# A change to a kernel

A Trainium2 kernel in raw Bass. Each change is traced through the code before it is run; then its result is given, and at the end why.

## The inputs

From the reference program:

~~~python
kernel_name = 'mk_gnn_preln_d4_gnn_r8_a297b7'
~~~

The reference program's inputs, by name, type and shape:

~~~text
x: float32 [6250, 128]
src: int32 [106250]
dst: int32 [106250]
edge_attr_128: float32 [106250, 128]
edge_attr_64: float32 [106250, 64]
L0_gnn_We: float32 [64, 128]
L0_gnn_be: float32 [128]
L0_gnn_W1: float32 [128, 128]
L0_gnn_b1: float32 [128]
L0_gnn_W2: float32 [128, 128]
L0_gnn_b2: float32 [128]
L0_gnn_gamma: float32 [128]
L0_gnn_beta: float32 [128]
L0_gnn_eps: float32 []
L1_gnn_W: float32 [128, 256]
L1_gnn_b: float32 [128]
L2_gnn_W_l: float32 [128, 128]
L2_gnn_b_l: float32 [128]
L2_gnn_W_r: float32 [128, 128]
L2_gnn_b_r: float32 [128]
L2_gnn_W_e: float32 [128, 128]
L2_gnn_att: float32 [8, 16]
L2_gnn_b_att: float32 [128]
L2_gnn_W1: float32 [128, 512]
L2_gnn_b1: float32 [512]
L2_gnn_W2: float32 [512, 128]
L2_gnn_b2: float32 [128]
L2_gnn_g1: float32 [128]
L2_gnn_be1: float32 [128]
L2_gnn_g2: float32 [128]
L2_gnn_be2: float32 [128]
L3_gnn_W1: float32 [128, 128]
L3_gnn_att_src1: float32 [4, 32]
L3_gnn_att_dst1: float32 [4, 32]
L3_gnn_b1: float32 [128]
L3_gnn_W2: float32 [128, 128]
L3_gnn_att_src2: float32 [1, 128]
L3_gnn_att_dst2: float32 [1, 128]
L3_gnn_b2: float32 [128]
~~~

## The kernel

This version passes the check below. Parts that the changes do not touch are left out, as marked.

~~~python
from collections import namedtuple
from contextlib import ExitStack
import concourse.bass as bass
import concourse.mybir as mybir
import numpy as np
F32 = mybir.dt.float32
I32 = mybir.dt.int32
ALU = mybir.AluOpType
ACT = mybir.ActivationFunctionType
AX = mybir.AxisListType.X
DVE = mybir.EngineType.DVE
SP = mybir.EngineType.SP
P = 128
D = 128
N = 6250
E = 106250
TPG = 4
GE = TPG * P
# ... lines 19 to 35 left out
AROUND = 16
# ... lines 37 to 50 left out
class At:
    def __init__(self, i, base, unroll=UNROLL):
        self.i, self.base, self.unroll = i, base, unroll
    def back(self, k):
        return At(self.i, self.base - k, self.unroll)
    def times(self, n, add=0):
        c = n * self.base + add
        return c if self.i is None else self.i * (n * self.unroll) + c
    def uses(self, slots, n=1):
        c = n * (self.base // slots + 1)
        return c if self.i is None else self.i * (n * (self.unroll // slots)) + c
    def nth(self, j=1, n=1):
        c = n * (self.base // 2) + j
        return c if self.i is None else self.i * n + c
    def slot(self, slots):
        return self.base % slots
    def exists(self):
        return self.i is not None or 0 <= self.base < G
    def batch(self):
        c = self.base // BATCH
        return c if self.i is None else self.i * (self.unroll // BATCH) + c
    def half(self):
        return self.base // BATCH % 2
    def closes(self, place):
        return self.exists() and self.base % BATCH == place
def within(nc, i, low, high):
    return nc.s_assert_within(i, low, high, skip_runtime_bounds_check_because="the loop's own bounds")
def sweep(nc, eng, first, steady, steady_end, last, emit):
    rounds = (steady_end + 1 - steady) // UNROLL
    for s in range(first, steady):
        emit(At(None, s))
    with eng.Fori(0, rounds) as i:
        i = within(nc, i, 0, rounds - 1)
        for j in range(UNROLL):
            emit(At(i, steady + j))
    for s in range(steady + rounds * UNROLL, last + 1):
        emit(At(None, s))
def sweep16(nc, eng, last, emit, first=AROUND):
    rounds = (G - first) // AROUND
    for t in range(first):
        emit(At(None, t, AROUND))
    with eng.Fori(0, rounds) as i:
        i = within(nc, i, 0, rounds - 1)
        for j in range(AROUND):
            emit(At(i, first + j, AROUND))
    for t in range(G, last + 1):
        emit(At(None, t, AROUND))
def chunk_of(t, off):
    n = t.base - off
    c = At(t.i, n // STEPS - BEHIND, AROUND // STEPS)
# ... lines 101 to 114 left out
def chunks(nc, eng, stages):
# ... lines 116 to 119 left out
    together(At(None, 0, 2))
    together(At(None, 1, 2), At(None, 2, 2))
    rounds = (CH - 3) // 2
    with eng.Fori(0, rounds) as i:
        i = within(nc, i, 0, rounds - 1)
        together(At(i, 3, 2), At(i, 4, 2))
def skewed(nc, eng, parts, stages):
    order = sorted(stages, key=lambda stage: (stage[1], -stage[0]))
# ... lines 128 to 133 left out
    for n in range(first):
        together(At(None, n, 2))
    with eng.Fori(0, rounds) as i:
        i = within(nc, i, 0, rounds - 1)
        together(At(i, first, 2))
        together(At(i, first + 1, 2))
    for n in range(first + 2 * rounds, CH + parts - 1):
        together(At(None, n, 2))
def wait_past(eng, sem, at, n, add):
    v = at.times(n, add)
    if at.i is not None or v > 0:
        eng.wait_ge(sem, v)
# ... lines 146 to 200 left out
        last = pe.transpose(out(b), source(b), ident[0:rows, 0:rows])
    return last
def piece(b):
    return slice(b * P, (b + 1) * P)
def node_phase(nc, name, ctx):
    def tile(part, shape, dt=F32):
        return ctx.enter_context(nc.sbuf_tensor(f"{name}_{part}", shape, dt))[:]
    return tile
def first_phase(nc, io, sb):
# ... lines 210 to 213 left out
    loads = [
# ... lines 215 to 219 left out
        (sb.L0_We, io.L0_We), (sb.L0_W1, io.L0_W1), (sb.L0_W2, io.L0_W2),
# ... lines 221 to 235 left out
        def tile(name, shape, dt=F32):
            return ctx.enter_context(nc.sbuf_tensor(f"setup_{name}", shape, dt))[:]
# ... lines 238 to 240 left out
        before = tile("before", [P, T], I32)
# ... lines 242 to 260 left out
        psum = sb.psum
        norm = LayerNorm(tile, "ln", s.ln, s.root)
        h = tile("h", [P, 2, TPG, D])
        bank = [psum[:, 6 + k, :] for k in range(2)]
# ... lines 265 to 406 left out
def edge_sweep(nc, io, sb, layer, narrow):
    W, WINDOWS = (NARROW, 1) if narrow else (P, TPG)
    AHEAD = 4 if narrow else 2
    H = {0: 0, 1: 1, 2: 8, 3: 4, 4: 1}[layer]
    soft = layer >= 2
    attr = {0: io.ea64T, 2: io.ea128T}.get(layer)
# ... lines 413 to 418 left out
    names = "onehot distance edge_term term_read relued scattered window_copied window_T order".split()
    if soft:
        names += ("onehotT_psum onehotT leaky logits logits_lane running lanes maxima_psum factor_log factor "
                  "factor_psum factor_copied shifted weights message").split()
    keeps = narrow and layer == 0
    s = sems(nc, phase, *names, "rel", gathered=8, attr=AHEAD, dst_rows=AHEAD, starts=AHEAD, onehot_out=8)
    rows_read = s.message if soft else s.term_read if layer == 0 else s.scattered
    with ExitStack() as ctx:
        def tile(name, shape, dt=F32):
            return ctx.enter_context(nc.sbuf_tensor(f"{phase}_{name}", shape, dt))[:]
        rel = sb.rel_group
        rows = tile("rows", [P, 8, TPG, width])
        onehot = tile("onehot", [P, 8, TPG, W])
        window = tile("window", [W, WINDOWS, D + H])
        if attr is not None:
            attrs = tile("attrs", [attr.shape[0], AHEAD, GE])
# ... lines 435 to 437 left out
        if layer == 2:
            distance = tile("distance", [P, TPG, W])
            one = tile("one", [P, 1])
            growth = tile("growth", [H, 2])
            relued = tile("relued", [P, 2, TPG, D])
        if soft:
            onehotT = tile("onehotT", [W, 2, GE])
            dst_rows = tile("dst_rows", [W, AHEAD, WINDOWS, dst_width])
            starts = tile("seg_starts", [H, AHEAD, GE + 1])
# ... lines 447 to 454 left out
        TERMS = 2 if narrow else 1
        term_bank = [sb.psum[:, k % TERMS, :] for k in range(2)]
# ... lines 457 to 465 left out
        with nc.Block() as block:
            @block.sync
            def _(sp):
                def store_onehot(g):
                    sp.wait_ge(s.onehot, g.times(1, 1))
                    sp.dma_start(io.onehots[bass.ds(g.times(1), 1)].rearrange("a p n -> (a p) n"),
                                 onehot[:, g.slot(8)].rearrange("p t w -> p (t w)")).then_inc(s.onehot_out[g.slot(8)], 16)
                def load(g):
# ... lines 474 to 476 left out
                    if layer != 1:
                        wait_past(sp, s.edge_term, g, 1, 1 - AHEAD)
                    if attr is not None:
                        sp.dma_start(attrs[:, g.slot(AHEAD), :], attr[:, bass.ds(g.times(GE), GE)]).then_inc(s.attr[g.slot(AHEAD)], 16)
                    if soft:
# ... lines 482 to 484 left out
                        for t in range(WINDOWS):
                            sp.dma_start(dst_rows[:, g.slot(AHEAD), t, :], dst_table[bass.ds(at[t], W), :]).then_inc(s.dst_rows[g.slot(AHEAD)], 16)
                        wait_past(sp, s.lanes, g, 1, 1 - AHEAD)
                        sp.dma_start(starts[:, g.slot(AHEAD), :],
                                     io.starts[0:1, bass.ds(g.times(GE), GE + 1)].rearrange("a n -> (a n)").partition_broadcast(H)).then_inc(s.starts[g.slot(AHEAD)], 16)
# ... lines 490 to 492 left out
                if keeps:
                    for g in range(G - 3, G):
                        store_onehot(At(None, g))
# ... lines 496 to 507 left out
            def _(act):
                def step(t):
                    g = t
                    if g.exists() and soft:
                        act.wait_ge(s.onehotT_psum, g.times(1, 1))
                        wait_past(act, s.edge_term, g, 1, -1)
                        act.activation(onehotT[:, g.slot(2)], onehotT_bank, ACT.Copy).then_inc(s.onehotT, 1)
                    g = t.back(3)
                    if g.exists() and soft:
                        act.wait_ge(s.shifted, g.times(1, 1))
                        wait_past(act, s.scattered, g, 1, -1)
                        act.activation(message[:, g.slot(2), :, D:D + H], shifted[:, g.slot(2)], ACT.Exp).then_inc(s.weights, 1)
                    g = t.back(4)
                    if g.exists():
                        act.wait_ge(s.scattered, g.times(1, 1))
# ... lines 523 to 525 left out
                    if g.exists() and layer == 0:
                        act.wait_ge(s.term_read, g.times(1, 1))
                        wait_past(act, s.scattered, g, 1, -1)
                        act.activation(message[:, g.slot(2)], term[:, g.slot(2)], ACT.Relu).then_inc(s.relued, 1)
# ... lines 530 to 535 left out
                    g = At(t.i, t.base + 1)
                    if g.exists() and layer == 2:
                        if g.base == 0:
                            act.wait_ge(s.order, FIRST)
                        wait_past(act, s.onehot, g, 1, 0)
                        wait_past(act, s.scattered, g, 1, -7)
# ... lines 542 to 547 left out
                        act.activation(onehot[:, g.slot(8)], distance, ACT.Relu, scale=-1.0, bias=one).then_inc(s.onehot, 1)
# ... lines 549 to 560 left out
                    if g.exists() and layer == 2:
                        act.wait_ge(s.edge_term, g.times(1, 1))
                        wait_past(act, s.term_read, g, 1, -1)
                        act.activation(relued[:, g.slot(2)].rearrange("p t n -> p (t n)"), term_bank[g.slot(2)], ACT.Relu, scale=0.8).then_inc(s.relued, 1)
# ... lines 565 to 568 left out
            def _(pe):
                def step(t):
# ... lines 571 to 578 left out
                    if g.exists() and soft:
                        pe.wait_ge(s.onehot, g.times(1, 1))
                        wait_past(pe, s.onehotT, g, 1, 0)
                        settle(pe)
                        for k in range(TPG):
                            last = pe.transpose(onehotT_bank[:, piece(k)], onehot[:, g.slot(8), k], sb.ident)
                        last.then_inc(s.onehotT_psum, 1)
                    g = t.back(4)
                    if g.exists():
                        wait_past(pe, s.window_copied, g, 1, 0)
                        pe.wait_ge(s.onehot, g.times(1, 1))
                        if soft:
                            pe.wait_ge(s.message, g.times(1, 1))
                        elif layer == 0:
                            pe.wait_ge(s.relued, g.times(1, 1))
                        else:
                            pe.wait_ge(s.gathered[g.slot(8)], g.uses(8, 16 * TPG))
                        for k in range(TPG):
                            what = rows[:, g.slot(8), k, :] if layer == 1 else message[:, g.slot(2), k, :]
                            last = pe.matmul(window_bank[:, 0 if narrow else k, :], onehot[:, g.slot(8), k], what,
                                             start=not narrow or k == 0, stop=not narrow or k == TPG - 1)
                        last.then_inc(s.scattered, 1)
                    g = t
                    if g.exists() and layer != 1:
                        wait_past(pe, s.term_read, g, 1, 1 - TERMS)
                        if attr is not None:
                            pe.wait_ge(s.attr[g.slot(AHEAD)], g.uses(AHEAD, 16))
                        if layer == 2:
                            pe.wait_ge(s.gathered[g.slot(8)], g.uses(8, 16 * TPG))
                        if soft:
                            pe.wait_ge(s.dst_rows[g.slot(AHEAD)], g.uses(AHEAD, 16 * WINDOWS))
                            pe.wait_ge(s.onehotT, g.times(1, 1))
                        for k in range(TPG):
                            out = term_bank[g.slot(2)][:, k * TERM:(k + 1) * TERM]
                            if attr is not None:
                                last = pe.matmul(out, attrs[:, g.slot(AHEAD), piece(k)], sb.L0_We if layer == 0 else sb.L2_We,
# ... lines 615 to 617 left out
                            if soft:
                                last = pe.matmul(out, onehotT[:, g.slot(2), piece(k)],
                                                 dst_rows[:, g.slot(AHEAD), 0 if narrow else k, dst_width - TERM:dst_width],
                                                 start=attr is None, stop=True)
                        last.then_inc(s.edge_term, 1)
# ... lines 623 to 647 left out
            def _(v):
# ... lines 649 to 669 left out
                def step(t):
# ... lines 671 to 691 left out
                    def onehots(g):
                        wait_past(v, s.scattered, g, 1, -7)
                        if keeps and g.base >= 8:
                            v.wait_ge(s.onehot_out[g.slot(8)], g.back(8).uses(8, 16))
                        v.tensor_tensor(onehot[:, g.slot(8)], sb.iota[:, 0:W].unsqueeze(1).broadcast_to([P, TPG, W]),
                                        rel[:, bass.ds(g.times(TPG), TPG)].unsqueeze(2).broadcast_to([P, TPG, W]), ALU.is_equal).then_inc(s.onehot, 1)
                    g = t.back(3)
                    if g.exists() and soft:
                        v.wait_ge(s.factor_psum, g.times(1, 1))
                        wait_past(v, s.weights, g, 1, -1)
                        v.tensor_tensor(shifted[:, g.slot(2)], logits[:, g.slot(2)], maxima_bank.rearrange("p (t h) -> p t h", t=TPG),
                                        ALU.subtract).then_inc(s.shifted, 1)
                    if At(t.i, t.base + 1).exists() and layer != 2:
                        onehots(At(t.i, t.base + 1))
# ... lines 706 to 709 left out
                    if g.exists() and layer == 0:
                        v.wait_ge(s.edge_term, g.times(1, 1))
                        v.wait_ge(s.gathered[g.slot(8)], g.uses(8, 16 * TPG))
                        wait_past(v, s.relued, g, 1, -1)
                        v.tensor_tensor(term[:, g.slot(2)], term_bank[g.slot(2)].rearrange("p (t n) -> p t n", t=TPG), rows[:, g.slot(8)], ALU.add).then_inc(s.term_read, 1)
                    if g.exists() and soft and layer != 2:
                        v.wait_ge(s.edge_term, g.times(1, 1))
                        v.wait_ge(s.gathered[g.slot(8)], g.uses(8, 16 * TPG))
                        wait_past(v, s.logits, g, 1, 0)
                        v.tensor_tensor(linear, term_bank[g.slot(2)][:, 0:TPG * H].rearrange("p (t h) -> p t h", t=TPG),
                                        rows[:, g.slot(8), :, D:D + H], ALU.add).then_inc(s.term_read, 1)
                    g = t.back(2)
                    if g.exists() and soft:
                        v.wait_ge(s.logits_lane, g.times(1, 1))
                        v.wait_ge(s.starts[g.slot(AHEAD)], g.uses(AHEAD, 16))
                        wait_past(v, s.factor_log, g, 1, 0)
                        before = running[:, 1 - g.slot(2), GE - 1:GE]
                        v.tensor_tensor_scan(running[:, g.slot(2)], starts[:, g.slot(AHEAD), 0:GE], lane_bank[0:H], before,
                                             ALU.add, ALU.max).then_inc(s.running, 1)
                    g = t.back(1)
                    if g.exists() and layer == 2:
                        v.wait_ge(s.relued, g.times(1, 1))
                        wait_past(v, s.logits, g, 1, -1)
                        v.scalar_tensor_tensor(term[:, g.slot(2)], term_bank[g.slot(2)].rearrange("p (t n) -> p t n", t=TPG), 0.2, relued[:, g.slot(2)],
                                               ALU.mult, ALU.add).then_inc(s.term_read, 1)
                    if g.exists() and soft and layer != 2:
                        v.wait_ge(s.term_read, g.times(1, 1))
# ... lines 737 to 739 left out
                    if g.exists() and soft:
                        v.wait_ge(s.running, g.times(1, 1))
                        wait_past(v, s.maxima_psum, g, 1, -1)
                        v.tensor_tensor_scan(maxima[:, g.slot(2), ::-1], starts[:, g.slot(AHEAD), GE:0:-1], running[:, g.slot(2), ::-1],
                                             NEG, ALU.add, ALU.max).then_inc(s.lanes, 1)
                    g = t.back(3)
                    if g.exists() and soft:
                        v.wait_ge(s.weights, g.times(1, 1))
                        wait_past(v, s.scattered, g, 1, -1)
# ... lines 749 to 752 left out
                    if g.exists() and soft and layer != 2:
                        v.wait_ge(s.lanes, g.times(1, 1))
                        wait_past(v, s.factor, g, 1, -1)
                        v.tensor_scalar(factor_log[:, g.slot(2):g.slot(2) + 1], running[:, 1 - g.slot(2), GE - 1:GE], maxima[:, g.slot(2), 0:1], 0.0,
                                        ALU.subtract, ALU.min).then_inc(s.factor_log, 1)
                    g = t.back(1)
                    if g.exists() and layer == 2:
                        v.wait_ge(s.term_read, g.times(1, 1))
                        v.tensor_tensor(term[:, g.slot(2)], term[:, g.slot(2)], sb.L2_att.unsqueeze(1).broadcast_to([P, TPG, D]), ALU.mult).then_inc(s.leaky, 1)
                    if g.exists() and layer == 2:
                        v.wait_ge(s.leaky, g.times(1, 1))
                        wait_past(v, s.shifted, g, 1, -1)
                        v.tensor_reduce(logits[:, g.slot(2)], term[:, g.slot(2)].rearrange("p t (h c) -> p t h c", h=H), AX, ALU.add).then_inc(s.logits, 1)
                if not narrow:
                    v.wait_ge(s.rel, 16)
                sweep(nc, v, -1, 7, G - 2, G + 4, step)
    phase_end(nc, s)
class MlpNodes:
    def __init__(self, nc, io, sb, tile, banks):
        self.io, self.sb = io, sb
        self.up_bank, self.down_bank = banks
        self.s = sems(nc, "nodes0", "scale", "mean_var", "var", "root", "rstd", "bn_scale", "bn_shift", in_=2, up=2, mid=2, down=2, out=2, stats=2)
        self.one_eps = tile("one_eps", [P, 1])
        self.h_in = tile("h_in", [P, 2, CN])
        self.mid = tile("mid", [P, 2, CN])
        self.stat = tile("stat", [P, NCH, 6])
        self.mean_var = tile("mean_var", [P, 2])
        self.std = tile("std", [P, 1])
    def combine(self, v, c):
        k, s = c.slot(2), self.s
        freed(v, s.up, c)
        v.scalar_tensor_tensor(self.h_in[:, k], self.sb.hT[:, chunk_nodes(c)], self.one_eps, self.sb.sums[:, chunk_nodes(c)],
                               ALU.mult, ALU.add).then_inc(s.in_[k], 1)
    def up(self, pe, c, t):
        k, s = c.slot(2), self.s
        pe.wait_ge(s.in_[k], c.nth())
        passed(pe, s.mid, c)
        settle(pe)
        pe.matmul(self.up_bank[:, 0:CN], self.sb.L0_W1, self.h_in[:, k], start=True, stop=True).then_inc(s.up[k], 1)
    def relu(self, act, c, t):
        k, s = c.slot(2), self.s
        act.wait_ge(s.up[k], c.nth())
        freed(act, s.down, c)
        act.activation(self.mid[:, k], self.up_bank[:, 0:CN], ACT.Relu, bias=self.sb.L0_b1).then_inc(s.mid[k], 1)
    def down(self, pe, c, t):
        k, s = c.slot(2), self.s
        pe.wait_ge(s.mid[k], c.nth())
        passed(pe, s.out, c)
        settle(pe)
        pe.matmul(self.down_bank[:, 0:CN], self.sb.L0_W2, self.mid[:, k], start=True, stop=True).then_inc(s.down[k], 1)
    def out(self, act, c, t):
        k, s = c.slot(2), self.s
        act.wait_ge(s.down[k], c.nth())
        act.wait_ge(s.in_[k], c.nth())
        settle(act)
        act.activation(self.sb.sums[:, chunk_nodes(c)], self.down_bank[:, 0:CN], ACT.Identity, bias=self.sb.L0_b2).then_inc(s.out[k], 1)
    def statistics(self, v, c, t):
        k, s = c.slot(2), self.s
        v.wait_ge(s.out[k], c.nth())
        passed(v, s.out, c)
        settle(v)
        v.bn_stats(self.stat[:, bass.ds(c.times(1), 1), :].rearrange("p c s -> p (c s)"), self.sb.sums[:, bass.ds(c.times(SN), SN)]).then_inc(s.stats[k], 1)
    def batch_norm(self, v):
        s, sb = self.s, self.sb
        v.wait_ge(s.stats[0], NCH - NCH // 2)
        v.wait_ge(s.stats[1], NCH // 2)
        v.bn_aggr(self.mean_var, self.stat.rearrange("p c s -> p (c s)")).then_inc(s.mean_var, 1)
        v.wait_ge(s.mean_var, 1)
        v.tensor_scalar(self.std, self.mean_var[:, 1:2], LN_EPS, None, ALU.add).then_inc(s.var, 1)
        v.wait_ge(s.root, 1)
        v.reciprocal(self.std, self.std).then_inc(s.rstd, 1)
        v.wait_ge(s.rstd, 1)
        v.tensor_tensor(sb.bn_scale, self.std, sb.L0_gamma, ALU.mult).then_inc(s.bn_scale, 1)
        v.wait_ge(s.bn_scale, 1)
        v.tensor_tensor(sb.bn_shift, sb.bn_scale, self.mean_var[:, 0:1], ALU.mult).then_inc(s.bn_shift, 1)
        v.wait_ge(s.bn_shift, 1)
        v.tensor_tensor(sb.bn_shift, sb.L0_beta, sb.bn_shift, ALU.subtract).then_inc(s.bn_shift, 1)
    def take_root(self, act):
        act.wait_ge(self.s.var, 1)
        act.activation(self.std, self.std, ACT.Sqrt).then_inc(self.s.root, 1)
# ... lines 833 to 839 stand in the diff
        def tile(name, shape, dt=F32):
# ... lines 841 to 847 stand in the diff
        nodes = MlpNodes(nc, io, sb, tile, [sb.psum[:, k, :] for k in (2, 3)])
        with nc.Block() as block:
            @block.sync
            def _(sp):
# ... lines 852 to 858 stand in the diff
                                 onehot[:, g.slot(8)].rearrange("p t w -> p (t w)")).then_inc(s.onehot_out[g.slot(8)], 16)
                def step(t):
                    if t.back(3).exists():
# ... lines 862 to 867 stand in the diff
            @block.gpsimd
            def _(pool):
                for g in range(G):
                    k = g % AROUND
                    if g >= AROUND:
                        pool.wait_ge(s.term_read, g + 1 - AROUND)
                    for t in range(TPG):
                        pool.indirect_dma_start(rows[:, k, t, :], None, io.table0[0:NCH * CN],
                                                bass.IndirectOffsetOnAxis(sb.sources[:, g * TPG + t:g * TPG + t + 1], 0)).then_inc(s.gathered[k], 16)
            @block.scalar
            def _(act):
                def step(t):
                    g = t.back(1)
                    if g.exists():
                        act.wait_ge(s.term_read, g.times(1, 1))
                        act.activation(term[:, g.slot(4)], term[:, g.slot(4)], ACT.Relu).then_inc(s.relued, 1)
                    node_steps(act, t, (2, nodes.relu), (4, nodes.out))
                sweep16(nc, act, LAST, step, 4 * AROUND)
                nodes.take_root(act)
            @block.tensor
# ... lines 888 to 896 stand in the diff
                    pe.wait_ge(s.onehot, g.times(1, 1))
                    pe.wait_ge(s.relued, g.times(1, 1))
                    wait_past(pe, s.order, g, 1, -1)
                    settle(pe)
# ... lines 901 to 906 stand in the diff
                    if t.back(3).exists():
                        scatter(t.back(3))
                    node_steps(pe, t, (1, nodes.up), (3, nodes.down))
                sweep16(nc, pe, LAST, step, 4 * AROUND)
            @block.vector
            def _(v):
                v.tensor_scalar(nodes.one_eps, sb.L0_eps, 1.0, None, ALU.add).then_inc(nodes.s.scale, 1)
                v.memset(sb.sums, 0.0).then_inc(s.cleared, 1)
                v.wait_ge(s.cleared, 1)
                v.wait_ge(nodes.s.scale, 1)
                loaded = {}
                def column(t, g):
                    if t.i is None:
                        _, at = nc.values_load_multi_w_load_instructions(sb.window_row[0:1, bass.ds(g.times(TPG), 1)], engines=[DVE], min_val=0, max_val=N,
                                                                         skip_runtime_bounds_check_because=BOUND)
                        return at[0]
                    if t.base % BATCH == 0:
                        row = sb.window_row[0:1, bass.ds(g.times(TPG), BATCH * TPG)].rearrange("a (g t) -> a g t", t=TPG)[:, :, 0]
                        _, at = nc.values_load_multi_w_load_instructions(row, engines=[DVE], min_val=0, max_val=N,
                                                                         skip_runtime_bounds_check_because=BOUND)
                        for k in range(BATCH):
                            loaded[t.base + k] = at[k]
                    return loaded[t.base]
                def onehots(g):
                    if g.back(8).exists():
                        v.wait_ge(s.scattered, g.back(8).times(1, 1))
                        v.wait_ge(s.onehot_out[g.slot(8)], g.back(8).uses(8, 16))
                    v.tensor_tensor(onehot[:, g.slot(8)], sb.iota[:, 0:W].unsqueeze(1).broadcast_to([P, TPG, W]),
                                    sb.rel_group[:, bass.ds(g.times(TPG), TPG)].unsqueeze(2).broadcast_to([P, TPG, W]), ALU.is_equal).then_inc(s.onehot, 1)
                def add_rows(g):
                    v.wait_ge(s.edge_term, g.times(1, 1))
                    v.wait_ge(s.gathered[g.slot(AROUND)], g.uses(AROUND, 16 * TPG))
                    wait_past(v, s.scattered, g, 1, -3)
                    v.tensor_tensor(term[:, g.slot(4)], term_bank[g.slot(4)].rearrange("p (t n) -> p t n", t=TPG), rows[:, g.slot(AROUND)], ALU.add).then_inc(s.term_read, 1)
                def add(t, g):
                    columns = sb.sums[:, bass.ds(column(t, g), W)]
                    v.wait_ge(s.scattered, g.times(1, 1))
                    wait_past(v, s.order, g, 1, 0)
                    v.tensor_tensor(columns, columns, window[g.slot(2)], ALU.add).then_inc(s.order, 1)
                def combine(v, c, t):
                    g = t.back(STEPS + 1)
                    if t.i is None and g.base >= G:
                        g = At(None, G - 1, AROUND)
                    v.wait_ge(s.order, g.times(1, 1))
                    nodes.combine(v, c)
                def step(t):
                    if t.exists():
                        onehots(t)
                        add_rows(t)
                    if t.back(4).exists():
                        add(t, t.back(4))
                    node_steps(v, t, (0, combine), (5, nodes.statistics))
                sweep16(nc, v, LAST, step, 4 * AROUND)
                nodes.batch_norm(v)
    phase_end(nc, tuple(s) + tuple(nodes.s))
class MeanNodes:
    def __init__(self, nc, io, sb, tile, banks):
        self.io, self.sb = io, sb
        self.own_bank, self.sum_bank, self.flip_bank, self.proj_bank = banks
        self.s = sems(nc, "nodes1", staged=2, products=2, degree=2, alone=2, inverse=2, mean=2, own=2, summed=2, x_new=2,
                      stats=2, mean_var=2, var=2, root=2, rstd=2, shift=2, h=2, flipped=2, kept=2, copied=2, proj=2, rows=2, stored=2)
        self.h_in = tile("h_in", [P, 2, CN])
        self.sum_in = tile("sum_in", [P, 2, CN])
        self.degree_in = tile("degree_in", [1, 2, CN])
        self.degree = tile("degree", [P, 2, CB])
        self.alone = tile("alone", [P, 2, CB])
        self.inverse = tile("inverse", [P, 2, CB])
        self.mean = tile("mean", [P, 2, CB, D])
        self.stat = tile("stat", [P, 2, CB, 6])
        self.mean_var = tile("mean_var", [P, 2, CB, 2])
        self.std = tile("std", [P, 2, CB])
        self.rstd = tile("rstd", [P, 2, CB])
        self.shift = tile("shift", [P, 2, CB])
        self.h = tile("h", [P, 2, CB, D])
        self.h_out = tile("h_out", [P, 2, CN])
        self.rows = tile("node_rows", [P, 2, CB, 2 * D])
        self.bias_own = self.own_bank[:, 0:CN].rearrange("p (b f) -> p b f", b=CB)
        self.own_sum = self.own_bank[:, CN:2 * CN].rearrange("p (b f) -> p b f", b=CB)
        self.sums = self.sum_bank[:, 0:CN].rearrange("p (b f) -> p b f", b=CB)
        self.degrees = self.sum_bank[:, CN:CN + CB]
        self.proj = self.proj_bank.rearrange("p (b f) -> p b f", b=CB)
    def stage(self, act, c):
# ... lines 989 to 995 left out
        k, s, sb = c.slot(2), self.s, self.sb
# ... lines 997 to 1102 left out
        k, s, io = c.slot(2), self.s, self.io
# ... lines 1104 to 1109 left out
def sum_sweep(nc, io, sb):
    W = NARROW
    phase = "sum1"
    names = "cleared flipped flat scattered order replicated".split()
    s = sems(nc, phase, *names, gathered=AROUND, onehot=AROUND, onehotT_out=4)
    LAST = STEPS * (NCH - 1 + BEHIND) + 14
    with ExitStack() as ctx:
        def tile(name, shape, dt=F32):
            return ctx.enter_context(nc.sbuf_tensor(f"{phase}_{name}", shape, dt))[:]
        rows = tile("rows", [P, AROUND, TPG, D + 1])
        onehot = tile("onehot", [P, AROUND, TPG, W])
# ... lines 1121 to 1127 left out
        with nc.Block() as block:
            @block.sync
            def _(sp):
                def load_onehot(g):
                    k = g.slot(AROUND)
                    if g.back(AROUND).exists():
                        sp.wait_ge(s.scattered, g.back(AROUND).times(1, 1))
                    sp.dma_start(onehot[:, k].rearrange("p t w -> p (t w)"),
                                 io.onehots[bass.ds(g.times(1), 1)].rearrange("a p n -> (a p) n")).then_inc(s.onehot[k], 16)
# ... lines 1137 to 1156 left out
            def _(pool):
                for g in range(G):
                    k = g % AROUND
                    if g >= AROUND:
                        pool.wait_ge(s.scattered, g + 1 - AROUND)
# ... lines 1162 to 1165 left out
            def _(act):
                def stage(act, c, t):
                    g = t.back(LAG + 2)
                    if t.i is None and g.base >= G:
                        g = At(None, G - 1, AROUND)
                    act.wait_ge(s.order, g.times(ORDER, ORDER))
                    nodes.stage(act, c)
                def step(t):
                    if t.exists():
# ... lines 1175 to 1177 left out
                        if t.back(AROUND).exists():
                            act.wait_ge(s.scattered, t.back(AROUND).times(1, 1))
# ... lines 1180 to 1184 left out
            def _(pe):
                def flip_onehot(g):
                    pe.wait_ge(s.onehot[g.slot(AROUND)], g.uses(AROUND, 16))
                    wait_past(pe, s.flat, g, 1, -1)
                    settle(pe)
                    for b in range(TPG):
                        last = pe.transpose(flip_bank[g.slot(2)][:, piece(b)], onehot[:, g.slot(AROUND), b], sb.ident)
                    last.then_inc(s.flipped, 1)
                def scatter(g):
# ... lines 1194 to 1198 left out
                    for b in range(TPG):
                        pe.matmul(window[q], rows[:, g.slot(AROUND), b, 0:D], onehot[:, k, b], start=b == 0, stop=b == TPG - 1)
                    pe.matmul(degrees[q], counts[:, k:k + 1], sb.ident[0:W, 0:W], start=True, stop=True).then_inc(s.scattered, 1)
# ... lines 1202 to 1209 left out
            def _(v):
                v.memset(sb.sums, 0.0).then_inc(s.cleared, 1)
                v.memset(sb.weight_sums[0:1], 0.0).then_inc(s.cleared, 1)
                v.wait_ge(s.cleared, 2)
# ... lines 1214 to 1226 left out
                def add(t, g):
                    at, q = column(t, g), g.slot(2)
                    v.wait_ge(s.scattered, g.times(1, 1))
# ... lines 1230 to 1242 left out
        self.io, self.sb, self.last = io, sb, layer == 4
# ... lines 1244 to 1331 left out
        k, s, io = c.slot(2), self.s, self.io
# ... lines 1333 to 1357 left out
def soft_sweep(nc, io, sb, layer):
    H = {2: 8, 3: 4, 4: 1}[layer]
    L, W = H * BATCH, NARROW
# ... lines 1361 to 1365 left out
    AHEAD = 4
    DST = AHEAD if full else BATCH
# ... lines 1368 to 1370 left out
    names = ("order cleared starts_in cont_in rows_T rows_out edge_term z leaky src_out logits lanes_out running backward fend carry_psum carry shift init_psum init maxima "
             "shifted factor_log weights_lane factor spread weights_T weights_out factor_psum factor_out columns message "
             "scattered window_copied window_T").split()
    s = sems(nc, phase, *names, gathered=AROUND, attr=AHEAD, dst_rows=DST, onehotT=4, onehot=4)
    with ExitStack() as ctx:
        def tile(name, shape, dt=F32):
            return ctx.enter_context(nc.sbuf_tensor(f"{phase}_{name}", shape, dt))[:]
        rows = tile("rows", [P, AROUND, TPG, width])
        onehot = tile("onehot", [P, 4, TPG, W])
# ... lines 1380 to 1384 left out
        weights = tile("weights", [P, 2, TPG, L])
# ... lines 1386 to 1394 left out
        if full:
            attrs = tile("attrs", [P, AHEAD, GE])
            dst_rows = tile("dst_rows", [2 * W, AHEAD, D])
# ... lines 1398 to 1403 left out
        term_bank = sb.psum[:, 0, :]
# ... lines 1405 to 1417 left out
        def added(act, t):
            g = t.back(LAG + 2)
            if t.i is None and g.base >= G:
                g = At(None, G - 1, AROUND)
            act.wait_ge(s.order, g.times(ORDER, ORDER))
        def side(g):
            return slice(g.slot(2) * W, g.slot(2) * W + W)
        def pair(g):
            return g.slot(8) // 2
        with nc.Block() as block:
            @block.sync
            def _(sp):
                def load_first(g):
                    k = g.slot(AHEAD)
                    wait_past(sp, s.edge_term, g, 1, 1 - AHEAD)
                    if full:
                        sp.dma_start(attrs[:, k], io.ea128T[:, bass.ds(g.times(GE), GE)]).then_inc(s.attr[k], 16)
# ... lines 1435 to 1439 left out
                    if full:
                        sp.dma_start(dst_rows[side(g), k], dst_table[bass.ds(at[0], W), :]).then_inc(s.dst_rows[k], 16)
                    else:
                        if g.base == 0 and g.i is None:
                            sp.wait_ge(s.cleared, CLEARED)
                        j = g.slot(BATCH)
                        sp.dma_start(dst_cols[side(g), j // 2, j::BATCH], dst_table[bass.ds(at[0], W), dst_width - H:dst_width],
                                     allow_slow_non_contiguous=True).then_inc(s.dst_rows[j], 16)
                def load_starts(g):
                    if g.back(BATCH).exists():
                        sp.wait_ge(s.backward, g.back(BATCH).uses(BATCH))
                    else:
                        sp.wait_ge(s.cleared, CLEARED)
# ... lines 1453 to 1457 left out
                def load_onehot(g):
                    k = g.slot(4)
                    wait_past(sp, s.scattered, g, 1, -3)
                    sp.dma_start(onehot[:, k].rearrange("p t w -> p (t w)"),
                                 io.onehots[bass.ds(g.times(1), 1)].rearrange("a p n -> (a p) n")).then_inc(s.onehot[k], 16)
# ... lines 1463 to 1486 left out
            def _(act):
                def take_sources(g):
                    for j in range(BATCH):
                        x = At(g.i, g.base + j, AROUND)
# ... lines 1491 to 1497 left out
                def step(t):
# ... lines 1499 to 1501 left out
                    if g.closes(0):
                        q = g.half()
                        act.wait_ge(s.weights_T, g.uses(BATCH))
                        if not full and g.back(2 * BATCH).exists():
                            act.wait_ge(s.scattered, g.back(BATCH).times(1))
                        act.activation(weights[:, q].rearrange("p t l -> p (t l)"), weights_bank, ACT.Copy).then_inc(s.weights_out, 1)
                    g = t.back(LAG)
                    if g.exists() and full:
                        act.wait_ge(s.weights_out, g.uses(BATCH))
                        wait_past(act, s.scattered, g, 1, -1)
                        j = g.slot(BATCH)
                        act.activation(message[:, g.slot(2), :, D:D + H], weights[:, g.half(), :, j::BATCH], ACT.Copy).then_inc(s.columns, 1)
# ... lines 1514 to 1519 left out
                    if g.exists() and full:
                        act.wait_ge(s.scattered, g.times(1, 1))
# ... lines 1522 to 1545 left out
            def _(pe):
                def edge_terms(g):
                    k = g.slot(AHEAD)
                    pe.wait_ge(s.gathered[g.slot(AROUND)], g.uses(AROUND, 16 * TPG))
                    wait_past(pe, s.rows_out, g, 1, 0)
                    settle(pe)
                    for b in range(TPG):
                        last = pe.transpose(rows_bank[:, piece(b)], rows[:, g.slot(AROUND), b, :], sb.ident)
                    last.then_inc(s.rows_T, 1)
                    wait_past(pe, s.z, g, 1, 0)
                    pe.wait_ge(s.attr[k], g.uses(AHEAD, 16))
                    pe.wait_ge(s.dst_rows[k], g.uses(AHEAD, 16))
                    pe.wait_ge(s.onehotT[pair(g)], g.uses(8, 16))
                    pe.matmul(term_bank, sb.L2_We, attrs[:, k], start=True, stop=False)
                    pe.matmul(term_bank, dst_rows[side(g), k], onehotT[side(g), pair(g)], start=False, stop=True).then_inc(s.edge_term, 1)
# ... lines 1561 to 1566 left out
                def dst_logits(g):
# ... lines 1568 to 1575 left out
                    pe.matmul(lane_bank[g.half()], dst_cols[:, j // 2], onehotT[:, pair(g)], start=j == 1, stop=False).then_inc(s.edge_term, 2)
# ... lines 1577 to 1582 left out
                def scatter(g):
                    k = g.slot(4)
                    wait_past(pe, s.window_copied, g, 1, 0)
                    pe.wait_ge(s.onehot[k], g.uses(4, 16))
                    pe.wait_ge(s.columns, g.times(1, 1))
                    pe.wait_ge(s.message, g.times(1, 1))
                    for b in range(TPG):
                        last = pe.matmul(window_bank, onehot[:, k, b], message[:, g.slot(2), b, :], start=b == 0, stop=b == TPG - 1)
                    last.then_inc(s.scattered, 1)
                def scatter_T(g):
# ... lines 1593 to 1595 left out
                    pe.wait_ge(s.onehot[k], g.uses(4, 16))
                    pe.wait_ge(s.weights_out, g.uses(BATCH))
                    settle(pe)
                    for b in range(TPG):
                        pe.matmul(bank[0:H, P:P + W], weights[:, q, b, j::BATCH], onehot[:, k, b], start=b == 0, stop=b == TPG - 1)
                    pe.wait_ge(s.message, g.times(1, 1))
                    settle(pe)
                    for b in range(TPG):
                        last = pe.matmul(bank[:, 0:W], message[:, g.slot(4), b, :], onehot[:, k, b], start=b == 0, stop=b == TPG - 1)
                    last.then_inc(s.scattered, 1)
# ... lines 1606 to 1611 left out
                def step(t):
                    if t.exists():
                        (edge_terms if full else dst_logits)(t)
# ... lines 1615 to 1653 left out
            def _(v):
                v.memset(sb.sums, 0.0).then_inc(s.cleared, 1)
                v.memset(sb.weight_sums[0:H], 0.0).then_inc(s.cleared, 1)
                v.memset(starts[:, GE:GE + 1], 0.0).then_inc(s.cleared, 1)
                v.memset(carry[:, 0:1], 0.0).then_inc(s.cleared, 1)
                if not full:
                    v.memset(dst_cols, 0.0).then_inc(s.cleared, 1)
                v.wait_ge(s.cleared, CLEARED)
# ... lines 1662 to 1674 left out
                def add(t, g):
# ... lines 1676 to 1683 left out
                    v.wait_ge(s.window_T if full else s.scattered, g.times(1, 1))
# ... lines 1685 to 1729 left out
                def weigh(g):
                    j = g.slot(BATCH)
                    v.wait_ge(s.weights_out, g.uses(BATCH))
                    wait_past(v, s.scattered, g, 1, -1 if full else -3)
# ... lines 1734 to 1737 left out
                def step(t):
# ... lines 1739 to 1757 left out
                    if g.exists() and full:
                        v.wait_ge(s.edge_term, g.times(1, 1))
                        v.wait_ge(s.rows_out, g.times(1, 1))
                        v.tensor_tensor(z[:, g.slot(2)], term_bank, z[:, g.slot(2)], ALU.add).then_inc(s.z, 1)
# ... lines 1762 to 1835 left out
def norm1_phase(nc, io, sb, name="norm1"):
# ... lines 1837 to 2029 left out
def ffn_phase(nc, io, sb, name="ffn"):
# ... lines 2031 to 2331 left out
def build(nc, io):
    def dram(name, shape):
        return nc.dram_tensor(name, shape, F32, kind="Internal").ap()
    io = named(
        **io,
        starts=dram("segment_starts", (1, EP + 1)), cont=dram("segment_goes_on", (1, EP)),
        rel_tile=dram("rel_tile", (P, T)), lane_starts=dram("lane_starts", (G // BATCH, 8 * BATCH, GE)), lane_cont=dram("lane_cont", (G // BATCH, 8 * BATCH, GE)),
        onehots=dram("onehots", (G, P, TPG * NARROW)), onehotsT=dram("onehotsT", (G, NARROW, GE)),
        table0=dram("table0", (NP, D)), table1=dram("table1", (NP, D + 1)),
# ... lines 2341 to 2344 left out
    with ExitStack() as ctx:
        def tile(name, shape, dt=F32):
            return ctx.enter_context(nc.sbuf_tensor(name, shape, dt))[:]
        sb = named(
# ... lines 2349 to 2357 left out
            L0_We=tile("L0_We", [64, D]), L0_W1=tile("L0_W1", [P, D]), L0_W2=tile("L0_W2", [P, D]),
# ... lines 2359 to 2369 left out
            psum=ctx.enter_context(nc.psum_tensor("psum", [P, 8, GE], F32))[:],
# ... lines 2371 to 2377 left out
def laid_out(a):
# ... lines 2379 to 2386 left out
    row = lambda x: np.asarray(x).reshape(-1)
# ... lines 2388 to 2390 left out
    return {
# ... lines 2392 to 2403 left out
        "ea64T": pad_rows(np.asarray(a["edge_attr_64"]), EP).T,
# ... lines 2405 to 2409 left out
        "L0_We": a["L0_gnn_We"], "L0_W1": a["L0_gnn_W1"], "L0_W2": a["L0_gnn_W2"],
# ... lines 2411 to 2426 left out
    arrays, io = {}, {}
# ... lines 2428 to 2430 left out
        io[name] = nc.dram_tensor(f"in_{name}", value.shape, mybir.dt.from_np(value.dtype), kind="ExternalInput").ap()
# ... lines 2432 to 2435 left out
~~~

## The check

Each version is built for the chip and then run in the instruction-level simulator with its race detector on. The run must end, and the outputs must be finite and agree with the reference within bounds. A version can fail by a data race, a semaphore race, a deadlock, NaN or inf, wrong values, a read of memory that it has not written, or a refusal by the build. The simulator fills memory that was never written with NaN and refuses most reads of bytes that still belong to an earlier tile.

## Change 1, to the kernel above

~~~diff
--- before.py
+++ after.py
@@ -833,7 +833,7 @@
 def term_sweep(nc, io, sb):
     W, AHEAD = NARROW, 8
     phase = "term0"
-    names = "cleared onehot edge_term term_read relued scattered order".split()
+    names = "cleared onehot edge_term term_read relued scattered order weights".split()
     s = sems(nc, phase, *names, gathered=AROUND, attr=AHEAD, onehot_out=8)
     LAST = STEPS * (NCH - 1 + BEHIND) + 8
     with ExitStack() as ctx:
@@ -841,7 +841,9 @@
             return ctx.enter_context(nc.sbuf_tensor(f"{phase}_{name}", shape, dt))[:]
         rows = tile("rows", [P, AROUND, TPG, D])
         onehot = tile("onehot", [P, 8, TPG, W])
-        attrs = tile("attrs", [64, AHEAD, GE])
+        attrs = tile("attrs", [P, AHEAD, GE // 2])
+        We = tile("We", [P, D])
+        halves = (slice(0, 64), slice(64, P))
         term = tile("term", [P, 4, TPG, D])
         term_bank = [sb.psum[:, k, :] for k in (0, 1, 6, 7)]
         window = [sb.psum[:, 4 + k, 0:W] for k in range(2)]
@@ -852,7 +854,8 @@
                 def load_attrs(g):
                     k = g.slot(AHEAD)
                     wait_past(sp, s.edge_term, g, 1, 1 - AHEAD)
-                    sp.dma_start(attrs[:, k, :], io.ea64T[:, bass.ds(g.times(GE), GE)]).then_inc(s.attr[k], 16)
+                    for h in range(2):
+                        sp.dma_start(attrs[halves[h], k, :], io.ea64T[:, bass.ds(g.times(GE, h * (GE // 2)), GE // 2)]).then_inc(s.attr[k], 16)
                 def store_onehot(g):
                     sp.wait_ge(s.onehot, g.times(1, 1))
                     sp.dma_start(io.onehots[bass.ds(g.times(1), 1)].rearrange("a p n -> (a p) n"),
@@ -862,6 +865,8 @@
                         store_onehot(t.back(3))
                     if t.exists():
                         load_attrs(t)
+                for h in range(2):
+                    sp.dma_start(We[halves[h]], io.L0_We).then_inc(s.weights, 16)
                 sweep16(nc, sp, G + 3, step, AROUND)
                 for k in range(8):
                     sp.wait_ge(s.onehot_out[k], 16 * (G // 8))
@@ -888,9 +893,10 @@
             def _(pe):
                 def edge_terms(g):
                     wait_past(pe, s.term_read, g, 1, -3)
-                    pe.wait_ge(s.attr[g.slot(AHEAD)], g.uses(AHEAD, 16))
-                    for b in range(TPG):
-                        last = pe.matmul(term_bank[g.slot(4)][:, piece(b)], attrs[:, g.slot(AHEAD), piece(b)], sb.L0_We, start=True, stop=True)
+                    pe.wait_ge(s.attr[g.slot(AHEAD)], g.uses(AHEAD, 32))
+                    for b in range(TPG // 2):
+                        for h in range(2):
+                            last = pe.matmul(term_bank[g.slot(4)][:, piece(2 * h + b)], attrs[halves[h], g.slot(AHEAD), piece(b)], We[halves[h]], start=True, stop=True)
                     last.then_inc(s.edge_term, 1)
                 def scatter(g):
                     q = g.slot(2)
@@ -901,6 +907,7 @@
                     for b in range(TPG):
                         last = pe.matmul(window[q], term[:, g.slot(4), b, :], onehot[:, g.slot(8), b], start=b == 0, stop=b == TPG - 1)
                     last.then_inc(s.scattered, 1)
+                pe.wait_ge(s.weights, 32)
                 def step(t):
                     if t.exists():
                         edge_terms(t)
~~~

### Trace

1. The hunks, in order.
- Hunk 1: adds the semaphore `weights`.
- Hunk 2: `attrs` goes from `[64, AHEAD, GE]` to `[P, AHEAD, GE // 2]` = [128, 8, 256]. It adds the tile `We` [128, 128] and `halves`, partitions 0:64 and 64:128.
- Hunk 3: `load_attrs` issues two DMAs per group, one per half, both on `s.attr[k]`.
- Hunk 4: two DMAs of `io.L0_We` into `We[halves[h]]`, each +16 on `s.weights`, ahead of the SP sweep.
- Hunk 5: `edge_terms` waits for 32 per use. Four matmuls write `term_bank[g.slot(4)]` (banks 0, 1, 6, 7), with operands from alternating partition halves.
- Hunk 6: `pe.wait_ge(s.weights, 32)` ahead of the TensorE sweep.

2. Space and shapes. `attrs` held 8 × 512 × 4 = 16384 bytes per partition, reserved on all 128 partitions; it now holds 8 × 256 × 4 = 8192. `We` adds 512 bytes, so the phase shrinks by 7680 bytes. `attrs[halves[h], k, :]` is [64, 256], and `io.ea64T[:, bass.ds(..., 256)]` is [64, 256]. `sb.L0_We` is `[64, D]` and is loaded from `io.L0_We`, which matches `We[halves[h]]` = [64, 128]. No DMA casts.

3. Source columns. `g.times(GE, h * (GE // 2))` is 512·g + 256·h. Group 0 reads 0:256 and 256:512. Group 9 reads 4608:4864 and 4864:5120. The last group ends at 512·G, as before. Partitions 0:64 hold the group's edges 0..255, and partitions 64:128 hold edges 256..511.

4. Which edges land in which columns?

| b | h | lhsT partitions, columns | edges | output |
|---|---|---|---|---|
| 0 | 0 | 0:64, 0:128 | 0..127 | `piece(0)` |
| 0 | 1 | 64:128, 0:128 | 256..383 | `piece(2)` |
| 1 | 0 | 0:64, 128:256 | 128..255 | `piece(1)` |
| 1 | 1 | 64:128, 128:256 | 384..511 | `piece(3)` |

Each piece j gets edges 128·j..128·j+127, the old layout that `add_rows` adds to `rows[:, g.slot(AROUND)]`. Both halves of `We` hold the same weights. The arithmetic is unchanged.

5. Accumulation bits. Every matmul has `start=True, stop=True`. Each clears the bits of the bank and overwrites its own 128 columns; the data of the other pieces stays. Nothing accumulates, so no partial sum is lost. The four pieces fill 512 fp32, one bank exactly.

6. `s.weights`. Two DMAs add 16 each and nothing else increments it. `pe.wait_ge(s.weights, 32)` asks for the full total, which is reached only when both have landed. It stands before the first `edge_terms`, so `We` is written before it is read. The DMAs have no wait in front, so no cycle forms. `phase_end(nc, tuple(s) + tuple(nodes.s))` takes in the new name with the others.

7. `s.attr[k]`: two DMAs now share it. Can the wait be met by a mix? `uses(8, 32)` is 32·(g // 8 + 1): 32 for groups 0..7, 64 for 8..15. In the loop with `first` = 64 and unroll 16, it is i·64 + 32·(base // 8 + 1); at i = 0, base 64 gives 288 = 9 uses × 32, and groups 0, 8, …, 64 are nine uses of slot 0. The next pair for slot k is issued behind `wait_past(sp, s.edge_term, g, 1, 1 - AHEAD)`: group 8 needs `edge_term` ≥ 1, which group 0's matmuls give after their wait on 32. A later group's increments therefore cannot fill an earlier wait, and each wait value is the full count of the DMAs issued so far. This suspicion closes.

8. Does `last.then_inc(s.edge_term, 1)` still cover all four matmuls, now that they sit in different row groups? The Trainium skill, "TensorE: Matmul & The Clock Gate", states that matmuls start and end in program order and that one increment on the last tile is sound. So the reload of slot k, and `add_rows` behind `v.wait_ge(s.edge_term, g.times(1, 1))`, follow all four. Reuse of the bank is held by `wait_past(pe, s.term_read, g, 1, -3)`: group 4 returns to bank 0 only at `term_read` ≥ 1.

9. Operand legality. For h = 1, lhsT `attrs[64:128]` and rhs `We[64:128]` both start at partition 64, with K = 64, and the output starts at PSUM partition 0. That is tile position (64, 0), a start the same page allows, with the row taken from the operands' start partition. The dtype is fp32 as before. The printed lines give the build nothing to refuse on operands.

10. The neighbours on TensorE. Before the change all four matmuls read partitions 0:64, one row tile. Now the sequence for group 0 is row tile 0 → bank 0 columns 0:128, row tile 64 → bank 0 columns 256:384, row tile 0 → 128:256, row tile 64 → 384:512. M = 128, so each write covers all four quadrants of the bank. Is anything placed between a row-tile-0 write and the row-tile-64 write that follows? The loop body is the `pe.matmul` line alone: no wait, no increment except on the last, and no `settle(pe)`, which `scatter` does carry ahead of its matmuls. Matmuls in distinct row groups run concurrently, their starts a few nanoseconds apart; program order of start and end does not keep their write streams apart. The Trainium skill, "PSUM — Partial Sum Buffer", states that different row tiles may not access one bank at the same time, that software must synchronise them, and that two such writes into one bank × quadrant raise the collision error; disjoint columns of one bank do not help. Here both row tiles write `term_bank[g.slot(4)]`, 128 columns each. The conflict stands, three times per group, from the second matmul of group 0 onward: bank 0, then 1, 6, 7, and round again to the last group.

11. Remaining places. `scatter` writes banks 4 and 5 and the node matmuls banks 2 and 3, none shared with `term_bank`. `sb.L0_We` is still loaded in `first_phase` and serves `edge_sweep`. The body of `settle` is left out, and it is not called in `edge_terms`. The removed lines carried one wait, replaced by the wait on 32.

12. Weighing. Shapes, indices, semaphore counts and first reads all close on printed lines (steps 2 to 9). One fault remains: TensorE writes from two row tiles into one PSUM bank with no semaphore between them (step 10). It is present on every schedule, at the first group of `term_sweep`, before any value is consumed. The forecast is a PSUM bank conflict, reported as a data race. A smaller chance remains that the builder refuses the pair or that the detector accepts queue order.

Verdict before the run: it fails with a data race (chance of passing: 17 in 100).

### Result

The version failed with a data race.

~~~text
PsumBankConflict: PSUM bank conflict (core 0): PE WRITE(psum) and the earlier PE WRITE(psum) both use PSUM bank 0, partitions 0-31, and nothing orders them: the earlier instruction is PE instruction #56 and engine PE is only synchronized with PE instructions through #55. PSUM collision: two Tensor Engine matmuls from different row tiles (stationary operands at SBUF partitions 0 and 64, tiling mode 64x128) write the same PSUM bank quadrant (partitions 0-127 and 0-127) without ordering. The PE array runs different row tiles of one tiling mode concurrently; on trn2 this is NRT error 1004 (PSUM_COLLISION) at 4 or more fp32 columns per matmul and silently wrong sums at 1-2 columns.
Prior Instruction I-4096 :  PE Matmult wait:S[term0_attr0]>=32 out=[dt.float32@psum_set:[[4096, 128], [1, 128]]] in=[dt.float32@term0_We_set:[[128, 64], [1, 128]], dt.float32@term0_attrs_set:[[2048, 64], [1, 128]]] start_tensor_calc=True stop_tensor_calc=True tile_size=(64, 128) tile_position=(0, 0) 
Current Instruction I-4097 :  PE Matmult out=[dt.float32@psum_set+256:[[4096, 128], [1, 128]]] in=[dt.float32@term0_We_set+8192:[[128, 64], [1, 128]], dt.float32@term0_attrs_set+131072:[[2048, 64], [1, 128]]] start_tensor_calc=True stop_tensor_calc=True tile_size=(64, 128) tile_position=(64, 0) 
~~~

## Trying a fix

Step 10 found this: I-4096 at `tile_position=(0, 0)` and I-4097 at `(64, 0)` both write bank 0, with PE synchronized only through #55. A repair must complete one half's writes before the other's. One counted wait suffices, leaving the banks and `add_rows` unchanged.

~~~diff
--- before.py
+++ after.py
@@ -834,5 +834,5 @@
     W, AHEAD = NARROW, 8
     phase = "term0"
-    names = "cleared onehot edge_term term_read relued scattered order weights".split()
+    names = "cleared onehot edge_term term_read relued scattered order weights first_half".split()
     s = sems(nc, phase, *names, gathered=AROUND, attr=AHEAD, onehot_out=8)
     LAST = STEPS * (NCH - 1 + BEHIND) + 8
@@ -895,6 +895,9 @@
                     wait_past(pe, s.term_read, g, 1, -3)
                     pe.wait_ge(s.attr[g.slot(AHEAD)], g.uses(AHEAD, 32))
-                    for b in range(TPG // 2):
-                        for h in range(2):
+                    for h in range(2):
+                        if h == 1:
+                            last.then_inc(s.first_half, 1)
+                            pe.wait_ge(s.first_half, g.times(1, 1))
+                        for b in range(TPG // 2):
                             last = pe.matmul(term_bank[g.slot(4)][:, piece(2 * h + b)], attrs[halves[h], g.slot(AHEAD), piece(b)], We[halves[h]], start=True, stop=True)
                     last.then_inc(s.edge_term, 1)
~~~

The first half's two matmuls now finish before the second half starts. The next group uses another bank, and a bank returns only behind `term_read`. The count rises once per group and the wait asks for `g.times(1, 1)`, whose increment comes earlier on the same engine, so no cycle forms. The layout and both DMAs stay. One more semaphore, and a fault hidden behind the first conflict, are the remaining risks; both look small. Chance of passing: 90 in 100.

The patched version passed the check.

The pass confirms the count and the wait on `first_half`, and with them the DMA split and `We`; no chip ran the patched version. It cures the fault and gives up the overlap of the two row tiles within a group. "A repair must complete one half's writes before the other's" is too strong: separate banks for the halves would also do. No other printed place in `term_sweep` needs the same repair.

## Why change 1 failed

The rule comes from the Trainium skill, "PSUM — Partial Sum Buffer": different row tiles may not write one bank × quadrant at once, and software must order them. The kernel before the change sent its four matmuls into one bank too, but all from partitions 0:64, one row tile.

A chip would be harmed: the page gives error 1004 at 4 or more fp32 columns per matmul, and these have 128.

The trace in hindsight. The forecast was right, and step 10 decided it: it named the two row tiles, the bank and the second matmul of group 0. The first run settles both doubts of step 12: the build accepted the pair, as step 9 expected, and the detector does not accept queue order across row tiles of one tiling mode that write the same bank and quadrant. That run stopped in group 0. The patched version ran to the end with the column mapping of step 4 and the wait values of steps 6 and 7 unchanged, and its pass supports them. Step 6's remark on `phase_end` rested on left-out lines.

To carry over. When a change spreads the operands of consecutive matmuls over different start partitions, list the row tile and the PSUM bank of each matmul. Two row tiles of one tiling mode writing the same bank and quadrant need a wait or an explicit drain between them or separate banks, even where their columns are disjoint.
